# Layer-0 expert phase: pool reuse waits, PSUM bank layout, and batched loading of the row and expert tables into registers

A Trainium2 kernel in Tile, reviewed for correctness before it was run.

## The reference

~~~python
import numpy as np
import jax
import jax.numpy as jnp
def _softmax(x, axis=-1):
    return jax.nn.softmax(x, axis=axis)
def _gelu(x):
    return jax.nn.gelu(x, approximate=True)
def _silu(x):
    return jax.nn.silu(x)
def _sigmoid(x):
    return jax.nn.sigmoid(x)
def _layernorm(x, axis=-1, eps=1e-05):
    m = jnp.mean(x, axis=axis, keepdims=True)
    v = jnp.var(x, axis=axis, keepdims=True)
    return (x - m) / jnp.sqrt(v + eps)
def _scatter_add(tgt, idx, src, axis=0):
    return tgt.at[idx].add(src)
def _segment_sum(src, seg, n):
    return jax.ops.segment_sum(src, seg, n)
kernel_name = 'mk_seq_preln_d2_jaxref_r8_b7c2e4'
def setup_inputs(seed: int=0):
    np.random.seed(seed)
    _w = jnp.asarray
    def _L0_attn_setup():
        import jax, jax.numpy as jnp
        import numpy as np
        B, T = (4, 256)
        D_MODEL = 128
        N_HEADS = 8
        HEAD_DIM = 32
        KV_LRANK = 64
        def _orthogonalize_per_head(w):
            chunks = w.reshape(N_HEADS, HEAD_DIM, D_MODEL)
            def ns(m):
                A = m @ m.T
                Bm = 1.5 * jnp.eye(HEAD_DIM, dtype=m.dtype) - 0.5 * A
                return Bm @ m
            return jax.vmap(ns)(chunks).reshape(w.shape)
        key = jax.random.key(seed)
        ks = jax.random.split(key, 6)
        def lin(k, out_dim, in_dim):
            bound = 1.0 / np.sqrt(in_dim)
            return jax.random.uniform(k, (out_dim, in_dim), jnp.float32, -bound, bound)
        Wq = _orthogonalize_per_head(lin(ks[0], N_HEADS * HEAD_DIM, D_MODEL))
        return {'x': jax.random.normal(ks[1], (B, T, D_MODEL), jnp.float32), 'Wq': Wq, 'Wkv_down': lin(ks[2], KV_LRANK, D_MODEL), 'Wk_up': lin(ks[3], N_HEADS * HEAD_DIM, KV_LRANK), 'Wv_up': lin(ks[4], N_HEADS * HEAD_DIM, KV_LRANK), 'Wo': lin(ks[5], D_MODEL, N_HEADS * HEAD_DIM)}
    _L0_attn_in = _L0_attn_setup()
    def _L0_ffn_setup():
        import jax, jax.numpy as jnp
        import numpy as np
        B, S, D, E, F = (2, 128, 128, 14, 256)
        key = jax.random.key(seed)
        k0, k1, k2, k3 = jax.random.split(key, 4)
        h = jax.random.normal(k0, (B, S, D), jnp.float32)
        gate_w = jax.random.normal(k1, (E, D), jnp.float32) * 0.02
        w1 = jax.random.normal(k2, (E, D, F), jnp.float32) * (1.0 / np.sqrt(D).astype(np.float32))
        b1 = jnp.zeros((E, F), jnp.float32)
        w2 = jax.random.normal(k3, (E, F, D), jnp.float32) * (1.0 / np.sqrt(F).astype(np.float32))
        b2 = jnp.zeros((E, D), jnp.float32)
        return {'h': h, 'gate_w': gate_w, 'w1': w1, 'b1': b1, 'w2': w2, 'b2': b2}
    _L0_ffn_in = _L0_ffn_setup()
    def _L1_attn_setup():
        import jax, jax.numpy as jnp
        import numpy as np
        D_MODEL = 128
        N_HEADS = 16
        HEAD_DIM = D_MODEL // N_HEADS
        EPS = 1e-06
        def _feature_map(t):
            return jax.nn.relu(t) + EPS
        key = jax.random.key(seed)
        ks = jax.random.split(key, 5)
        b, s = (2, 256)
        x = jax.random.normal(ks[0], (b, s, D_MODEL), dtype=jnp.float32)
        scale = 1.0 / np.sqrt(D_MODEL)
        Wq = jax.random.normal(ks[1], (D_MODEL, D_MODEL), dtype=jnp.float32) * scale
        Wk = jax.random.normal(ks[2], (D_MODEL, D_MODEL), dtype=jnp.float32) * scale
        Wv = jax.random.normal(ks[3], (D_MODEL, D_MODEL), dtype=jnp.float32) * scale
        Wo = jax.random.normal(ks[4], (D_MODEL, D_MODEL), dtype=jnp.float32) * scale
        return {'x': x, 'Wq': Wq, 'Wk': Wk, 'Wv': Wv, 'Wo': Wo}
    _L1_attn_in = _L1_attn_setup()
    def _L1_ffn_setup():
        import math
        import jax, jax.numpy as jnp
        import numpy as np
        D_MODEL = 128
        D_FF = 512
        N_EXPERTS = 8
        CAPACITY_FACTOR = 1.25
        L, B = (64, 8)
        def _route(tokens, router_w):
            T = tokens.shape[0]
            E = router_w.shape[0]
            capacity = int(math.ceil(T / E * CAPACITY_FACTOR))
            logits = tokens @ router_w.T
            probs = jax.nn.softmax(logits, axis=-1)
            top1_idx = jnp.argmax(probs, axis=-1)
            top1_prob = jnp.max(probs, axis=-1)
            order = jnp.lexsort((-top1_prob, top1_idx))
            sorted_e = top1_idx[order]
            counts = jnp.bincount(top1_idx, length=E)
            start = jnp.cumsum(counts) - counts
            pos_in_group = jnp.arange(T) - start[sorted_e]
            keep_sorted = pos_in_group < capacity
            keep = jnp.zeros((T,), bool).at[order].set(keep_sorted)
            return jnp.where(keep, top1_idx, 0).astype(jnp.int32)
        key = jax.random.key(seed)
        ks = jax.random.split(key, 6)
        s_in = 1.0 / math.sqrt(D_MODEL)
        s_ff = 1.0 / math.sqrt(D_FF)
        return {'x': jax.random.normal(ks[0], (L, B, D_MODEL), dtype=jnp.float32), 'router_w': jax.random.uniform(ks[1], (N_EXPERTS, D_MODEL), minval=-s_in, maxval=s_in), 'W1': jax.random.uniform(ks[2], (N_EXPERTS, D_MODEL, D_FF), minval=-s_in, maxval=s_in), 'b1': jax.random.uniform(ks[3], (N_EXPERTS, D_FF), minval=-s_in, maxval=s_in), 'W2': jax.random.uniform(ks[4], (N_EXPERTS, D_FF, D_MODEL), minval=-s_ff, maxval=s_ff), 'b2': jax.random.uniform(ks[5], (N_EXPERTS, D_MODEL), minval=-s_ff, maxval=s_ff)}
    _L1_ffn_in = _L1_ffn_setup()
    _d = {'L0_attn_x': _L0_attn_in['x'], 'L0_attn_Wq': _L0_attn_in['Wq'], 'L0_attn_Wkv_down': _L0_attn_in['Wkv_down'], 'L0_attn_Wk_up': _L0_attn_in['Wk_up'], 'L0_attn_Wv_up': _L0_attn_in['Wv_up'], 'L0_attn_Wo': _L0_attn_in['Wo'], 'L0_ffn_gate_w': _L0_ffn_in['gate_w'], 'L0_ffn_w1': _L0_ffn_in['w1'], 'L0_ffn_b1': _L0_ffn_in['b1'], 'L0_ffn_w2': _L0_ffn_in['w2'], 'L0_ffn_b2': _L0_ffn_in['b2'], 'L1_attn_Wq': _L1_attn_in['Wq'], 'L1_attn_Wk': _L1_attn_in['Wk'], 'L1_attn_Wv': _L1_attn_in['Wv'], 'L1_attn_Wo': _L1_attn_in['Wo'], 'L1_ffn_router_w': _L1_ffn_in['router_w'], 'L1_ffn_W1': _L1_ffn_in['W1'], 'L1_ffn_b1': _L1_ffn_in['b1'], 'L1_ffn_W2': _L1_ffn_in['W2'], 'L1_ffn_b2': _L1_ffn_in['b2']}
    _x0 = _d['L0_attn_x']
    _d['L0_attn_x'] = jax.random.normal(jax.random.fold_in(jax.random.key(seed), 1), (8, 1024, 128), dtype=_x0.dtype)
    del _x0
    return _d
def reference(L0_attn_x, L0_attn_Wq, L0_attn_Wkv_down, L0_attn_Wk_up, L0_attn_Wv_up, L0_attn_Wo, L0_ffn_gate_w, L0_ffn_w1, L0_ffn_b1, L0_ffn_w2, L0_ffn_b2, L1_attn_Wq, L1_attn_Wk, L1_attn_Wv, L1_attn_Wo, L1_ffn_router_w, L1_ffn_W1, L1_ffn_b1, L1_ffn_W2, L1_ffn_b2):
    def _L0_attn_ref(x, Wq, Wkv_down, Wk_up, Wv_up, Wo):
        import jax, jax.numpy as jnp
        import numpy as np
        B, T = (4, 256)
        D_MODEL = 128
        N_HEADS = 8
        HEAD_DIM = 32
        KV_LRANK = 64
        def _orthogonalize_per_head(w):
            chunks = w.reshape(N_HEADS, HEAD_DIM, D_MODEL)
            def ns(m):
                A = m @ m.T
                Bm = 1.5 * jnp.eye(HEAD_DIM, dtype=m.dtype) - 0.5 * A
                return Bm @ m
            return jax.vmap(ns)(chunks).reshape(w.shape)
        b, t, _ = x.shape
        q = (x @ Wq.T).reshape(b, t, N_HEADS, HEAD_DIM)
        kv_latent = x @ Wkv_down.T
        k = (kv_latent @ Wk_up.T).reshape(b, t, N_HEADS, HEAD_DIM)
        v = (kv_latent @ Wv_up.T).reshape(b, t, N_HEADS, HEAD_DIM)
        scale = HEAD_DIM ** (-0.5)
        scores = jnp.einsum('bqhd,bkhd->bhqk', q, k) * scale
        attn = jax.nn.softmax(scores, axis=-1)
        out = jnp.einsum('bhqk,bkhd->bqhd', attn, v)
        out = out.reshape(b, t, N_HEADS * HEAD_DIM)
        return out @ Wo.T
    def _L0_ffn_ref(h, gate_w, w1, b1, w2, b2):
        import jax, jax.numpy as jnp
        import numpy as np
        B, S, D, E, F = (2, 128, 128, 14, 256)
        Bb, Ss, Dd = h.shape
        x = h.reshape(Bb * Ss, Dd)
        logits = x @ gate_w.T
        probs = jax.nn.softmax(logits, axis=-1)
        top2_p, top2_i = jax.lax.top_k(probs, 2)
        w = top2_p / jnp.maximum(top2_p.sum(-1, keepdims=True), 1e-10)
        hh = jnp.einsum('nd,edf->nef', x, w1) + b1
        hh = jax.nn.gelu(hh, approximate=False)
        all_out = jnp.einsum('nef,efd->ned', hh, w2) + b2
        n = jnp.arange(x.shape[0])
        out0 = all_out[n, top2_i[:, 0]]
        out1 = all_out[n, top2_i[:, 1]]
        moe_out = w[:, 0:1] * out0 + w[:, 1:2] * out1
        result = jnp.clip(x + moe_out, -100.0, 100.0).reshape(Bb, Ss, Dd)
        return result
    def _L1_attn_ref(x, Wq, Wk, Wv, Wo):
        import jax, jax.numpy as jnp
        import numpy as np
        D_MODEL = 128
        N_HEADS = 16
        HEAD_DIM = D_MODEL // N_HEADS
        EPS = 1e-06
        def _feature_map(t):
            return jax.nn.relu(t) + EPS
        b, s, _ = x.shape
        q = (x @ Wq.T).reshape(b, s, N_HEADS, HEAD_DIM)
        k = (x @ Wk.T).reshape(b, s, N_HEADS, HEAD_DIM)
        v = (x @ Wv.T).reshape(b, s, N_HEADS, HEAD_DIM)
        q = _feature_map(q).transpose(0, 2, 1, 3)
        k = _feature_map(k).transpose(0, 2, 1, 3)
        v = v.transpose(0, 2, 1, 3)
        kv = jnp.einsum('bhsd,bhsm->bhsdm', k, v)
        kv_cum = jnp.cumsum(kv, axis=2)
        out = jnp.einsum('bhsd,bhsdm->bhsm', q, kv_cum)
        k_cum = jnp.cumsum(k, axis=2)
        z = 1.0 / (jnp.einsum('bhsd,bhsd->bhs', q, k_cum) + EPS)
        out = out * z[..., None]
        out = out.transpose(0, 2, 1, 3).reshape(b, s, D_MODEL)
        return out @ Wo.T
    def _L1_ffn_ref(x, router_w, W1, b1, W2, b2):
        import math
        import jax, jax.numpy as jnp
        import numpy as np
        D_MODEL = 128
        D_FF = 512
        N_EXPERTS = 8
        CAPACITY_FACTOR = 1.25
        L, B = (64, 8)
        def _route(tokens, router_w):
            T = tokens.shape[0]
            E = router_w.shape[0]
            capacity = int(math.ceil(T / E * CAPACITY_FACTOR))
            logits = tokens @ router_w.T
            probs = jax.nn.softmax(logits, axis=-1)
            top1_idx = jnp.argmax(probs, axis=-1)
            top1_prob = jnp.max(probs, axis=-1)
            order = jnp.lexsort((-top1_prob, top1_idx))
            sorted_e = top1_idx[order]
            counts = jnp.bincount(top1_idx, length=E)
            start = jnp.cumsum(counts) - counts
            pos_in_group = jnp.arange(T) - start[sorted_e]
            keep_sorted = pos_in_group < capacity
            keep = jnp.zeros((T,), bool).at[order].set(keep_sorted)
            return jnp.where(keep, top1_idx, 0).astype(jnp.int32)
        Lx, Bx, D = x.shape
        T = Lx * Bx
        E = router_w.shape[0]
        tokens = x.reshape(T, D)
        final_e = _route(tokens, router_w)
        out = jnp.zeros_like(tokens)
        for e in range(E):
            h = jax.nn.relu(tokens @ W1[e] + b1[e])
            y = h @ W2[e] + b2[e]
            out = out + jnp.where((final_e == e)[:, None], y, 0.0)
        return out.reshape(Lx, Bx, D)
    x = L0_attn_x
    x = x + _L0_attn_ref(_layernorm(x, axis=-1), L0_attn_Wq, L0_attn_Wkv_down, L0_attn_Wk_up, L0_attn_Wv_up, L0_attn_Wo)
    x = x + _L0_ffn_ref(_layernorm(x, axis=-1), L0_ffn_gate_w, L0_ffn_w1, L0_ffn_b1, L0_ffn_w2, L0_ffn_b2)
    x = x + _L1_attn_ref(_layernorm(x, axis=-1), L1_attn_Wq, L1_attn_Wk, L1_attn_Wv, L1_attn_Wo)
    x = x + _L1_ffn_ref(_layernorm(x, axis=-1), L1_ffn_router_w, L1_ffn_W1, L1_ffn_b1, L1_ffn_W2, L1_ffn_b2)
    return x
_drawn_inputs = setup_inputs
def setup_inputs(seed=0):
    import zlib
    import numpy as np
    out = dict(_drawn_inputs(seed))
    spreads = {'L0_ffn_b1': (0.0, 0.1), 'L0_ffn_b2': (0.0, 0.1)}
    factors = {'L1_ffn_b1': 5.535, 'L1_ffn_b2': 4.466}
    for name, (base, spread) in spreads.items():
        noise = np.random.default_rng([zlib.crc32(name.encode()), seed]).standard_normal(out[name].shape)
        drawn = base * np.exp(spread * noise) if base else spread * noise
        out[name] = jnp.asarray(drawn.astype(out[name].dtype))
    for name, factor in factors.items():
        out[name] = (out[name] * factor).astype(out[name].dtype)
    return out
~~~

## The kernel before

This version passed the check below.

Parts that the change does not touch are left out, as marked.

~~~python
from contextlib import ExitStack
import concourse.bass as bass
import concourse.tile as tile
from concourse import mybir
from concourse._compat import with_exitstack
F32 = mybir.dt.float32
BF16 = mybir.dt.bfloat16
U32 = mybir.dt.uint32
AF = mybir.ActivationFunctionType
ALU = mybir.AluOpType
AX = mybir.AxisListType
PSUM = bass.MemoryType.PSUM
P = 128
NB = 8
T = 1024
D = 128
CPB = T // P
NCHUNK = NB * CPB
LN_EPS = 1e-5
HD0 = 32
SCALE0 = HD0 ** -0.5
R0 = 64
E0, F0 = 14, 256
K0 = F0 // P
CAP0 = NB * T
TW0 = 256
TI0 = TW0 // P
NT0 = 2 * NB * T // TW0 + E0
REG0 = TW0 + CAP0
ROWS0 = E0 * REG0 + TW0
B_W1, B_W2, B_B1, B_B2 = 0, F0, F0 + K0 * D, F0 + K0 * D + K0
B_END = B_B2 + D
H1, HD1 = 16, 8
VW = HD1 + 1
FEPS = 1e-6
# ... lines 36 to 39 left out
NOT_AN_EXPERT = 1000.0
BLK = 512
CPK = BLK // P
NBLK = NB * T // BLK
C_ID, C_CAUS, C_LOW, C_BD, C_HM, C_I14, C_I8, C_SCAN = 0, 128, 256, 384, 528, 532, 546, 554
C_E0 = 618
C_TW = C_E0 + E0 + 1
C_J = C_TW + CAP0 // TW0
C_END = C_J + NT0
# ... lines 49 to 54 left out
):
    nc = tc.nc
    keep = ctx.enter_context(tc.tile_pool(name="keep", bufs=1))
    stat = ctx.enter_context(tc.tile_pool(name="stat", bufs=2))
    xs = []
    for b in range(NB):
        xb = keep.tile([P, CPB, D], F32, name=f"x{b}", tag=f"x{b}")
        xs.append(xb)
    nc.sync.dma_start(out=xs[0], in_=x[0].rearrange("(c p) d -> p c d", p=P))
    cst = keep.tile([P, C_END], F32, name="cst")
    nc.scalar.dma_start(out=cst, in_=consts)
# ... lines 66 to 71 left out
    ones = keep.tile([P, P], F32, name="ones")
    nc.gpsimd.memset(ones, 1.0)
    mhalf = keep.tile([P, CPB], F32, name="mhalf")
    nc.gpsimd.memset(mhalf, -0.5)
    xT = [None] * NB
    mvs = [keep.tile([P, CPB, 2], F32, name=f"mv{b}", tag=f"mv{b}") for b in range(NB)]
    rstds = [keep.tile([P, CPB], F32, name=f"rs{b}", tag=f"rs{b}") for b in range(NB)]
    def ln_stats(b):
        st = stat.tile([P, CPB, 6], F32, name="bnst")
# ... lines 81 to 83 left out
        ve = stat.tile([P, CPB], F32, name="ve")
# ... lines 85 to 90 left out
    def ln_pieces(b, work, psum, ptag):
        xn = []
        def first():
            ln_stats(b)
            xn.append(work.tile([P, CPB, D], F32, name="xn"))
        def half(h):
            tp = psum.tile([P, CPK, P], F32, name="tp", tag=ptag)
# ... lines 98 to 101 left out
            nc.vector.tensor_copy(xT[b][:, h * BLK:(h + 1) * BLK], tp.rearrange("p c t -> p (c t)"))
        return [first, lambda: half(0), lambda: half(1)]
    def probabilities(b, w_sb, ne, psum, ptag):
        lg = psum.tile([P, CPB, ne], F32, name="lg", tag=ptag)
        for c in range(CPB):
            nc.tensor.matmul(
                lg[:, c, :], lhsT=xT[b][:, c * P:(c + 1) * P], rhs=w_sb, start=True, stop=True
            )
        shape = [P, CPB, ne]
        mx = stat.tile([P, CPB], F32, name="mx")
        nc.vector.tensor_reduce(mx, lg, AX.X, ALU.max)
        pr = stat.tile(shape, F32, name="pr", tag=f"pr{ne}")
        nc.vector.tensor_tensor(pr, lg, mx.unsqueeze(2).to_broadcast(shape), ALU.subtract)
        nc.scalar.activation(pr, pr, AF.Exp)
        sm = stat.tile([P, CPB], F32, name="sm")
        nc.vector.tensor_reduce(sm, pr, AX.X, ALU.add)
        nc.vector.reciprocal(sm, sm)
        nc.vector.tensor_tensor(pr, pr, sm.unsqueeze(2).to_broadcast(shape), ALU.mult)
        return pr
    def first_of_largest(pr, ne, indices, oh, fi=None):
        shape = [P, CPB, ne]
        pm = stat.tile([P, CPB], F32, name="pm")
        nc.vector.tensor_reduce(pm, pr, AX.X, ALU.max)
        cand = stat.tile(shape, F32, name="cand", tag=f"cand{ne}")
# ... lines 126 to 129 left out
        if fi is None:
            fi = stat.tile([P, CPB], F32, name="fi")
        nc.vector.tensor_reduce(fi, cand, AX.X, ALU.min)
        nc.vector.tensor_tensor(oh, cand, fi.unsqueeze(2).to_broadcast(shape), ALU.is_equal)
        return pm
    layer0 = ctx.enter_context(ExitStack())
    routes = layer0.enter_context(tc.tile_pool(name="routes", bufs=1))
    dram = ctx.enter_context(tc.tile_pool(name="dram", bufs=1, space=bass.MemoryType.DRAM))
    rows_in = dram.tile([ROWS0, D], F32, name="rows_in")
    rows_out = dram.tile([NT0 * TW0, D], F32, name="rows_out")
    chosen = routes.tile([P, 2, NB, CPB], F32, name="chosen")
    shares = routes.tile([P, 2, NB, CPB], F32, name="shares")
    ranks = routes.tile([P, 2, NB, CPB], F32, name="ranks")
    counts = routes.tile([P, E0], F32, name="counts")
    nc.gpsimd.memset(counts, 0.0)
    found = routes.tile([P, NB, 2, CPB], U32, name="found")
    layer0w = ctx.enter_context(ExitStack())
    blob = layer0w.enter_context(tc.tile_pool(name="blob", bufs=1)).tile([P, E0, B_END], F32, name="blob")
    with ExitStack() as ph:
        wts = ph.enter_context(tc.tile_pool(name="a_w", bufs=1))
        work = ph.enter_context(tc.tile_pool(name="a_work", bufs=2))
        stat0 = ph.enter_context(tc.tile_pool(name="a_stat", bufs=2))
        sc = ph.enter_context(tc.tile_pool(name="a_sc", bufs=6, space=PSUM))
        pvd = ph.enter_context(tc.tile_pool(name="a_pvd", bufs=1, space=PSUM))
        ph.enter_context(tc.manual_schedule(engines={mybir.EngineType.PE}))
        wkd_sb = wts.tile([P, R0], F32, name="wkd_sb")
        nc.scalar.dma_start(out=wkd_sb, in_=wkd)
        wku_sb = wts.tile([R0, 2 * P], F32, name="wku_sb")
        nc.scalar.dma_start(out=wku_sb, in_=wku)
        wq_sb = wts.tile([P, 2 * P], F32, name="wq_sb")
        nc.scalar.dma_start(out=wq_sb, in_=wq)
        wvu_sb = wts.tile([R0, 8 * HD0], F32, name="wvu_sb")
        nc.scalar.dma_start(out=wvu_sb, in_=wvu)
        wo0_sb = wts.tile([P, 2, D], F32, name="wo0_sb")
        nc.scalar.dma_start(out=wo0_sb, in_=wo0.rearrange("(g p) d -> p g d", p=P))
        gate_sb = wts.tile([P, E0], F32, name="gate_sb")
        nc.scalar.dma_start(out=gate_sb, in_=gate)
        ones_h = wts.tile([P, P], BF16, name="ones_h")
        nc.gpsimd.memset(ones_h, 1.0)
        for b in range(1, NB):
            nc.sync.dma_start(out=xs[b], in_=x[b].rearrange("(c p) d -> p c d", p=P))
        nc.sync.dma_start(out=blob, in_=blob0)
        nil = work.tile([P, TI0 * D], F32, name="nil", tag="nums")
        nc.gpsimd.memset(nil, 0.0)
        nc.gpsimd.dma_start(
            out=rows_in[:E0 * REG0, :].rearrange("(e r) d -> e r d", e=E0)[:, :TW0, :].rearrange(
                "e (p i) d -> p e (i d)", i=TI0
            ),
            in_=nil.unsqueeze(1).to_broadcast([P, E0, TI0 * D]),
        )
        nc.gpsimd.dma_start(
            out=rows_in[E0 * REG0:, :].rearrange("(p i) d -> p (i d)", i=TI0), in_=nil
        )
        kvls, vs, outs = {}, {}, {}
        qTs, kTs, nmps, nbs = {}, {}, {}, {}
        def bank(shape=(P, BLK), name="sc"):
            return sc.tile(list(shape), F32, name=name, tag="sc")
        def ln_pieces0(b, xn):
            def first():
                ln_stats(b)
                xT[b] = work.tile([P, T], F32, name="xT")
                xn.append(work.tile([P, CPB, D], F32, name="xn"))
# ... lines 192 to 196 left out
            def half(h):
# ... lines 198 to 200 left out
                nc.scalar.copy(xT[b][:, h * BLK:(h + 1) * BLK], tp.rearrange("p c t -> p (c t)"))
            return [first, lambda: half(0), lambda: half(1)]
        def prep_batch(b):
            kvls[b] = kvl = work.tile([R0, T], F32, name="kvl")
            vs[b] = v = work.tile([P, CPB, 8 * HD0], F32, name="v")
            outs[b] = work.tile([P, 2, T], F32, name="outT")
            def latent(h):
                ps = bank(name="lat")
                cols = slice(h * BLK, (h + 1) * BLK)
                nc.tensor.matmul(ps[:R0, :], lhsT=wkd_sb, rhs=xT[b][:, cols], start=True, stop=True)
                nc.scalar.copy(kvl[:, cols], ps[:R0, :])
            def values(c2):
                ps = bank((P, 2, 8 * HD0), "val")
                for i in range(2):
                    c = 2 * c2 + i
                    nc.tensor.matmul(
                        ps[:, i, :], lhsT=kvl[:, c * P:(c + 1) * P], rhs=wvu_sb, start=True, stop=True
                    )
                nc.scalar.copy(v[:, 2 * c2:2 * c2 + 2, :], ps)
            return (
                ln_pieces0(b, [])
                + [lambda h=h: latent(h) for h in range(2)]
                + [lambda c2=c2: values(c2) for c2 in range(CPB // 2)]
            )
        def prep_group(n):
            b, g = divmod(n, 2)
            qTs[n] = qT = work.tile([P, T], F32, name="qT", bufs=3)
            kTs[n] = kT = work.tile([P, T], F32, name="kT", bufs=3)
            nmps[n] = stat0.tile([P, 4, CPB, 2], F32, name="nmp")
            nbs[n] = work.tile([P, T], BF16, name="nb")
            def project(dst, w, src, h):
                cols = slice(h * BLK, (h + 1) * BLK)
                ps = bank(name="prj")
                nc.tensor.matmul(ps, lhsT=w[:, g * P:(g + 1) * P], rhs=src[b][:, cols], start=True, stop=True)
                nc.scalar.copy(dst[:, cols], ps)
            return [
                lambda dst=dst, w=w, src=src, h=h: project(dst, w, src, h)
                for h in range(2) for dst, w, src in ((qT, wq_sb, xT), (kT, wku_sb, kvls))
            ]
        def largest(n, qc, kb, hp):
            for h in (2 * hp, 2 * hp + 1):
                r = slice(32 * h, 32 * h + 32)
                ps = bank(name="big")
                nc.tensor.matmul(
                    ps, lhsT=qTs[n][r, qc * P:(qc + 1) * P], rhs=kTs[n][r, kb * BLK:(kb + 1) * BLK],
                    start=True, stop=True,
                )
                nc.vector.tensor_reduce(nmps[n][:, h, qc, kb:kb + 1], ps, AX.X, ALU.max, negate=True)
        def spread(n, qb):
            nm = stat0.tile([P, 4, CPK], F32, name="nm")
            nc.vector.tensor_reduce(nm, nmps[n][:, :, qb * CPK:(qb + 1) * CPK, :], AX.X, ALU.min)
            ps = bank(name="nmt")
            nc.tensor.transpose(ps[:4 * CPK, :P], nm.rearrange("p h c -> p (h c)"), ident)
            parts = [stat0.tile([4 * CPK, P], BF16, name=f"part{i}") for i in range(3)]
            rest = stat0.tile([4 * CPK, P], F32, name="rest_m")
# ... lines 256 to 259 left out
            for i in range(3):
                for h in range(4):
                    row = 32 * h + i
                    nc.sync.dma_start(
                        out=nbs[n][row:row + 1, qb * BLK:(qb + 1) * BLK].rearrange("o (c t) -> o c t", c=CPK),
                        in_=parts[i][CPK * h:CPK * (h + 1), :],
                    )
        def scores(n, qb, kc, hp, e):
            cols = slice(qb * BLK, (qb + 1) * BLK)
            for h in (2 * hp, 2 * hp + 1):
                r = slice(32 * h, 32 * h + 32)
                r3 = slice(32 * h, 32 * h + 3)
                st = bank(name="st")
                nc.tensor.matmul(st, lhsT=ones_h[r3, :], rhs=nbs[n][r3, cols], start=True, stop=False)
                nc.tensor.matmul(
                    st, lhsT=kTs[n][r, kc * P:(kc + 1) * P], rhs=qTs[n][r, cols], start=False, stop=True
                )
                nc.scalar.activation(e[:, h, :], st, AF.Exp, scale=SCALE0)
        vds, tops = {}, []
        def weigh(n, qb, kc, e, den):
            b, g = divmod(n, 2)
            key = (n, qb, den)
            if kc == 0:
                vds[key] = pvd.tile([P, BLK], F32, name="den" if den else "num")
# ... lines 284 to 290 left out
            if kc == CPB - 1:
                s = work.tile([P, BLK], F32, name="dens" if den else "nums")
                nc.scalar.copy(s, vds.pop(key))
                if den:
                    top = tops.pop()
                    def divide(i):
                        cols = slice(i * 64, (i + 1) * 64)
                        nc.vector.reciprocal(s[:, cols], s[:, cols])
                        nc.gpsimd.tensor_tensor(
                            outs[b][:, g, qb * BLK + i * 64:qb * BLK + (i + 1) * 64], top[:, cols], s[:, cols],
                            ALU.mult,
                        )
                    return [lambda i=i: divide(i) for i in range(BLK // 64)]
                tops.append(s)
            return []
        def finish_batch(b):
            def project(h):
# ... lines 308 to 318 left out
            def weights():
# ... lines 320 to 322 left out
                oh1 = stat0.tile(shape, F32, name="oh1")
                oh2 = stat0.tile(shape, F32, name="oh2", bufs=1)
                picked.extend((oh1, oh2))
                p1 = first_of_largest(pr, E0, i14, oh1, chosen[:, 0, b, :])
                rest = stat0.tile(shape, F32, name="rest", bufs=1)
                nc.vector.scalar_tensor_tensor(rest, oh1, -2.0, pr, ALU.mult, ALU.add)
                p2 = first_of_largest(rest, E0, i14, oh2, chosen[:, 1, b, :])
                s = stat0.tile([P, CPB], F32, name="s12")
# ... lines 331 to 335 left out
            def places():
                shape = [P, CPB, E0]
                flat = "p c e -> p (c e)"
                both = stat0.tile(shape, F32, name="rest", bufs=1)
                nc.vector.tensor_tensor(both, picked[0], picked[1], ALU.add)
                ahead = stat0.tile(shape, F32, name="ahead", bufs=1)
# ... lines 342 to 346 left out
                nc.tensor.matmul(
                    ps.rearrange(flat), lhsT=below, rhs=both.rearrange(flat), start=True, stop=False
                )
                nc.tensor.matmul(
                    ps.rearrange(flat), lhsT=ones, rhs=ahead.rearrange(flat), start=False, stop=True
                )
                at = stat0.tile([P, 2, CPB], U32, name="at")
                for k in range(2):
                    pick = stat0.tile(shape, F32, name="cand", tag=f"cand{E0}")
                    nc.vector.tensor_tensor(pick, ps, picked[k], ALU.mult)
                    nc.vector.tensor_reduce(ranks[:, k, b, :], pick, AX.X, ALU.add)
                    to = stat0.tile([P, CPB], F32, name="to")
                    nc.vector.scalar_tensor_tensor(
                        to, chosen[:, k, b, :], float(REG0), ranks[:, k, b, :], ALU.mult, ALU.add
                    )
                    nc.vector.tensor_scalar(at[:, k, :], to, float(TW0), None, ALU.add)
                for c in range(CPB):
                    for k in range(2):
# ... lines 365 to 369 left out
                        tc.add_to_no_dep_group("rows_in", ins.ins)
            return [lambda: project(0), lambda: project(1)] + ln_pieces0(b, xn) + [weights, places]
        NG = 2 * NB
        HALF = [(qb, kc, hp) for qb in range(2) for kc in range(CPB) for hp in range(2)]
        def smax_step(n, u):
            qc, kb, hp = u // 4, (u // 2) % 2, u % 2
            largest(n, qc, kb, 1 - hp)
        for piece in prep_batch(0) + prep_group(0):
            piece()
        more = prep_group(1)
        for u in range(len(HALF)):
            smax_step(0, u)
            if u % 16 == 15:
                spread(0, u // 16)
            if u % 8 == 7:
                more[u // 8]()
        weighing, dividing = None, []
        for n in range(NG):
            b, g = divmod(n, 2)
            pieces = []
            if g == 0 and b + 1 < NB:
                pieces += prep_batch(b + 1)
                late_group = n + 2
            if g == 1 and b:
                pieces += finish_batch(b - 1)
            pieces = [(p,) for p in pieces]
            if n + 2 < NG:
                pieces.append(None)
            done, queue = 0, []
            for p in pieces:
                queue += prep_group(n + 2) if p is None else list(p)
            for u, (qb, kc, hp) in enumerate(HALF):
                if hp == 0:
                    e = work.tile([P, 4, BLK], F32, name="e", bufs=3)
                scores(n, qb, kc, hp, e)
                if n + 1 < NG:
                    smax_step(n + 1, u)
                    if u % 16 == 15:
                        spread(n + 1, u // 16)
                if weighing is not None:
                    dividing += weigh(*weighing, den=hp == 1)
                if dividing:
                    dividing.pop(0)()
                if hp == 1:
                    weighing = (n, qb, kc, e)
                upto = (u + 1) * len(queue) // len(HALF)
                for piece in queue[done:upto]:
                    piece()
                done = upto
        weigh(*weighing, den=False)
        for piece in weigh(*weighing, den=True):
            piece()
        for piece in finish_batch(NB - 1):
            piece()
    with ExitStack() as ph:
        tab = ph.enter_context(tc.tile_pool(name="b_tab", bufs=1))
        work = ph.enter_context(tc.tile_pool(name="b_work", bufs=2))
        px = ph.enter_context(tc.tile_pool(name="b_px", bufs=2, space=PSUM))
        ph_ps = ph.enter_context(tc.tile_pool(name="b_ph", bufs=3, space=PSUM))
        py_ps = ph.enter_context(tc.tile_pool(name="b_py", bufs=2, space=PSUM))
        pc = ph.enter_context(tc.tile_pool(name="b_pc", bufs=1, space=PSUM))
        tot = pc.tile([P, E0], F32, name="tot")
        nc.tensor.matmul(tot, lhsT=ones, rhs=counts, start=True, stop=True)
        per = CAP0 // TW0
        grid = tab.tile([P, E0, per], F32, name="grid")
        nc.vector.tensor_tensor(
            grid, tot.unsqueeze(2).to_broadcast([P, E0, per]),
            cst[:, C_TW:C_TW + per].unsqueeze(1).to_broadcast([P, E0, per]), ALU.is_gt,
        )
        tiles = tab.tile([P, E0], F32, name="tiles")
        nc.vector.tensor_reduce(tiles, grid, AX.X, ALU.add)
        base = tab.tile([P, E0], F32, name="base")
        upto = tab.tile([P, E0], F32, name="upto")
        nc.vector.tensor_tensor_scan(upto, ones[:, :E0], tiles, 0.0, ALU.mult, ALU.add)
        jshape = [1, NT0, E0]
        past = tab.tile(jshape, F32, name="past")
        nc.vector.tensor_tensor(
            past, upto[0:1].unsqueeze(1).to_broadcast(jshape),
            cst[0:1, C_J:C_J + NT0].unsqueeze(2).to_broadcast(jshape), ALU.is_le,
        )
        ej = tab.tile([1, NT0], F32, name="ej")
        nc.vector.tensor_reduce(ej, past, AX.X, ALU.add)
        nc.vector.tensor_scalar(ej, ej, float(E0 - 1), None, ALU.min)
        exp_j = tab.tile([1, NT0], mybir.dt.int32, name="exp_j")
        nc.vector.tensor_copy(exp_j, ej)
        lead = tab.tile([P, E0 + 1], F32, name="lead")
        nc.vector.scalar_tensor_tensor(base, upto, float(-TW0), tot, ALU.mult, ALU.add)
        nc.vector.tensor_copy(lead[:, E0:], cst[:, C_E0 + E0:C_E0 + E0 + 1])
        nc.vector.tensor_tensor(lead[:, :E0], base, cst[:, C_E0:C_E0 + E0], ALU.add)
        hop = tab.tile([P, E0], F32, name="hop")
        nc.vector.tensor_tensor(hop, lead[:, 1:], lead[:, :E0], ALU.subtract)
        nc.vector.tensor_tensor(past, past, hop[0:1].unsqueeze(1).to_broadcast(jshape), ALU.mult)
        rj = tab.tile([1, NT0], F32, name="rj")
        nc.vector.tensor_reduce(rj, past, AX.X, ALU.add)
        nc.vector.scalar_tensor_tensor(rj, cst[0:1, C_J:C_J + NT0], float(TW0), rj, ALU.mult, ALU.add)
        nc.vector.tensor_scalar(rj, rj, lead[0:1, 0:1], float(E0 * REG0), ALU.add, ALU.min)
        row_j = tab.tile([1, NT0], mybir.dt.int32, name="row_j")
        nc.vector.tensor_copy(row_j, rj)
        def fetch(j):
            r = nc.sync.value_load(row_j[0:1, j:j + 1], min_val=0, max_val=ROWS0 - TW0)
            t = work.tile([P, TI0, D], F32, name="xr", bufs=6)
            nc.sync.dma_start(
                out=t, in_=rows_in[bass.ds(r, TW0), :].rearrange("(p i) d -> p i d", i=TI0)
            )
            return t
        def stage(j):
            e = nc.vector.value_load(exp_j[0:1, j:j + 1], min_val=0, max_val=E0 - 1)
            t = work.tile([P, 1, B_END], F32, name="wt", bufs=3)
            nc.vector.tensor_copy(t, blob[:, bass.ds(e, 1), :])
            return t[:, 0, :]
        def turn(t):
            ps = px.tile([P, TI0, P], F32, name="px")
            for i in range(TI0):
                nc.tensor.transpose(ps[:, i, :], t[:, i, :], ident)
            xt = work.tile([P, TW0], F32, name="xt", bufs=3)
            nc.vector.tensor_copy(xt, ps.rearrange("p i t -> p (i t)"))
            return xt
        def hidden0(w, xt):
            g = work.tile([P, K0, TW0], F32, name="g", bufs=3)
            ps = ph_ps.tile([P, K0, TW0], F32, name="ph")
            for k in range(K0):
                nc.tensor.matmul(
                    ps[:, k, :], lhsT=w[:, B_W1 + k * P:B_W1 + (k + 1) * P], rhs=xt, start=True, stop=True
                )
                nc.scalar.activation(g[:, k, :], ps[:, k, :], AF.Gelu, bias=w[:, B_B1 + k:B_B1 + k + 1])
            return g
        def output0(j, w, g):
            ps = py_ps.tile([P, TI0, D], F32, name="py")
            for i in range(TI0):
                for k in range(K0):
                    nc.tensor.matmul(
                        ps[:, i, :], lhsT=g[:, k, i * P:(i + 1) * P],
                        rhs=w[:, B_W2 + k * D:B_W2 + (k + 1) * D], start=k == 0, stop=k == K0 - 1,
                    )
            y = work.tile([P, TI0, D], F32, name="y", bufs=4)
            nc.vector.tensor_tensor(
                y, ps, w[:, B_B2:B_B2 + D].unsqueeze(1).to_broadcast([P, TI0, D]), ALU.add
            )
            nc.gpsimd.dma_start(
                out=rows_out[j * TW0:(j + 1) * TW0, :].rearrange("(p i) d -> p i d", i=TI0), in_=y
            )
        with tc.manual_schedule(
            engines={mybir.EngineType.PE, mybir.EngineType.DVE, mybir.EngineType.SP}
        ):
            made, ahead = [], [fetch(j) for j in range(4)]
            ready = [(stage(0), turn(ahead.pop(0)))]
            for j in range(NT0):
                if j + 4 < NT0:
                    ahead.append(fetch(j + 4))
                if ahead:
                    ready.append((stage(j + 1), turn(ahead.pop(0))))
                w, xt = ready.pop(0)
                made.append((j, w, hidden0(w, xt)))
                if len(made) > 1:
                    output0(*made.pop(0))
            output0(*made.pop(0))
        shape = [P, CPB, E0]
        for b in range(NB):
            for k in range(2):
                pick = work.tile(shape, F32, name="pick")
                nc.vector.tensor_tensor(
                    pick, chosen[:, k, b, :].unsqueeze(2).to_broadcast(shape),
                    cst[:, C_J:C_J + E0].unsqueeze(1).to_broadcast(shape), ALU.is_equal,
                )
                nc.vector.tensor_tensor(pick, pick, base.unsqueeze(1).to_broadcast(shape), ALU.mult)
                to = work.tile([P, CPB], F32, name="to")
                nc.vector.tensor_reduce(to, pick, AX.X, ALU.add)
                nc.vector.tensor_tensor(found[:, b, k, :], ranks[:, k, b, :], to, ALU.subtract)
    layer0w.close()
    def combine(b, work):
        got = work.tile([P, 2, CPB, D], F32, name="got")
        for c in range(CPB):
            for k in range(2):
                nc.gpsimd.indirect_dma_start(
                    out=got[:, k, c, :], out_offset=None, in_=rows_out,
                    in_offset=bass.IndirectOffsetOnAxis(ap=found[:, b, k, c:c + 1], axis=0),
                )
        acc = work.tile([P, CPB, D], F32, name="acc", bufs=1)
        for c in range(CPB):
            ln_apply(acc[:, c, :], b, c)
            for k in range(2):
                nc.vector.scalar_tensor_tensor(
                    acc[:, c, :], got[:, k, c, :], shares[:, k, b, c:c + 1], acc[:, c, :], ALU.mult, ALU.add
                )
        nc.vector.tensor_scalar(acc, acc, -100.0, 100.0, ALU.max, ALU.min)
        nc.gpsimd.tensor_tensor(xs[b], xs[b], acc, ALU.add)
    tokens = ctx.enter_context(tc.tile_pool(name="tokens", bufs=1))
    xT = [tokens.tile([P, T], F32, name=f"xT{b}", tag=f"xT{b}") for b in range(NB)]
    ohs = [keep.tile([P, CPB, E1], F32, name=f"oh{b}", tag=f"oh{b}") for b in range(NB)]
    pv = keep.tile([P, E1, NCHUNK], F32, name="pv")
    late = ctx.enter_context(tc.tile_pool(name="late", bufs=1))
    w1_sb, w2_sb = [], []
    for e in range(E1):
        t = late.tile([P, F1], F32, name=f"W1_{e}", tag=f"W1_{e}")
        nc.sync.dma_start(out=t, in_=w1b[e])
        w1_sb.append(t)
        t = late.tile([P, K1, D], F32, name=f"W2_{e}", tag=f"W2_{e}")
        nc.sync.dma_start(out=t, in_=w2b[e].rearrange("(k p) d -> p k d", p=P))
        w2_sb.append(t)
    b1_sb = late.tile([P, E1, K1], F32, name="B1_sb")
    nc.scalar.dma_start(out=b1_sb, in_=b1b)
    b2_sb = late.tile([E1, D], F32, name="B2_sb")
    nc.scalar.dma_start(out=b2_sb, in_=b2b)
    b2_0 = late.tile([P, D], F32, name="B2_0")
    nc.scalar.dma_start(out=b2_0, in_=b2b[0:1, :].to_broadcast([P, D]))
    with ExitStack() as ph:
        wts = ph.enter_context(tc.tile_pool(name="c_w", bufs=1))
        work = ph.enter_context(tc.tile_pool(name="c_work", bufs=2))
        pa = ph.enter_context(tc.tile_pool(name="c_pa", bufs=4, space=PSUM))
        po = ph.enter_context(tc.tile_pool(name="c_po", bufs=2, space=PSUM))
        pm = ph.enter_context(tc.tile_pool(name="c_pm", bufs=2, space=PSUM))
        wq_sb = wts.tile([P, D], F32, name="wq1_sb")
        nc.scalar.dma_start(out=wq_sb, in_=wq1)
        wkv_sb = wts.tile([P, 2 * D], F32, name="wkv1_sb")
        nc.scalar.dma_start(out=wkv_sb, in_=wkv1)
        wo_sb = wts.tile([P, D], F32, name="wo1_sb")
        nc.scalar.dma_start(out=wo_sb, in_=wo1)
        router_sb = wts.tile([P, E1], F32, name="router_sb")
        nc.scalar.dma_start(out=router_sb, in_=router)
        def linear_attention(b):
            for piece in ln_pieces(b, work, pm, "pm"):
                piece()
            qT = work.tile([P, T], F32, name="qT1")
            kT = work.tile([P, T], F32, name="kT1")
            for h in range(2):
                cols = slice(h * BLK, (h + 1) * BLK)
                for dst, w in ((qT, wq_sb), (kT, wkv_sb[:, :D])):
                    ps = pm.tile([P, BLK], F32, name="ps", tag="pm")
                    nc.tensor.matmul(ps, lhsT=w, rhs=xT[b][:, cols], start=True, stop=True)
                    nc.vector.tensor_scalar(dst[:, cols], ps, 0.0, FEPS, ALU.max, ALU.add)
            qm = work.tile([P, 4, T], F32, name="qm", bufs=1)
            for j in range(4):
                nc.vector.tensor_scalar(qm[:, j, :], qT, headmask[:, j:j + 1], None, ALU.mult)
            state = work.tile([P, H1 * VW], F32, name="state", bufs=3)
            nc.gpsimd.memset(state, 0.0)
            for h in range(2):
                att = work.tile([P, CPK, D], F32, name="att")
                for i in range(CPK):
                    c = h * CPK + i
                    cols = slice(c * P, (c + 1) * P)
                    ps = pm.tile([P, 2 * D], F32, name="ps", tag="pm")
                    nc.tensor.matmul(ps, lhsT=xT[b][:, cols], rhs=wkv_sb, start=True, stop=True)
                    kk = work.tile([P, D], F32, name="kk")
                    nc.vector.tensor_scalar(kk, ps[:, :D], 0.0, FEPS, ALU.max, ALU.add)
                    va = work.tile([P, H1, VW], F32, name="va")
# ... lines 615 to 618 left out
                    am = work.tile([P, H1, P], F32, name="am")
                    for g in range(4):
                        r = slice(32 * g, 32 * g + 32)
                        a = pa.tile([P, 4, P], F32, name="a")
                        nc.tensor.matmul(a, lhsT=kT[r, cols], rhs=qm[r, :, cols], start=True, stop=True)
                        nc.vector.tensor_tensor(
                            am[:, 4 * g:4 * g + 4, :], a,
                            causal.unsqueeze(1).to_broadcast([P, 4, P]), ALU.mult,
                        )
                    o = po.tile([P, H1, VW], F32, name="o")
                    nc.tensor.matmul(
                        o.rearrange("p h m -> p (h m)"), lhsT=qT[:, cols], rhs=state,
                        start=True, stop=False,
                    )
                    for hh in range(H1):
# ... lines 634 to 637 left out
                    if c < CPB - 1:
                        ps = pm.tile([P, H1 * VW], F32, name="ps", tag="pm")
                        nc.tensor.matmul(
                            ps, lhsT=kk, rhs=va.rearrange("p h m -> p (h m)"), start=True, stop=True
                        )
                        add = work.tile([P, H1 * VW], F32, name="add")
                        nc.vector.tensor_tensor(add, ps, blockdiag, ALU.mult)
                        after = work.tile([P, H1 * VW], F32, name="state", bufs=3)
                        nc.gpsimd.tensor_tensor(after, state, add, ALU.add)
                        state = after
                    z = work.tile([P, H1], F32, name="z")
# ... lines 649 to 654 left out
                tp = pm.tile([P, CPK, P], F32, name="ps", tag="pm")
                for i in range(CPK):
                    nc.tensor.transpose(tp[:, i, :], att[:, i, :], ident)
                attT = work.tile([P, CPK, P], F32, name="attT", bufs=1)
                nc.scalar.copy(attT, tp)
                py = pm.tile([P, CPK, D], F32, name="ps", tag="pm")
                for i in range(CPK):
                    nc.tensor.matmul(py[:, i, :], lhsT=attT[:, i, :], rhs=wo_sb, start=True, stop=True)
                xv = xs[b][:, h * CPK:(h + 1) * CPK, :]
                nc.vector.tensor_tensor(xv, py, xv, ALU.add)
        def route(b):
            for piece in ln_pieces(b, work, pm, "pm"):
                piece()
            pr = probabilities(b, router_sb, E1, pm, "pm")
            top = first_of_largest(pr, E1, cst[:, C_I8:C_I8 + E1], ohs[b])
            nc.vector.tensor_tensor(
                pv[:, :, b * CPB:(b + 1) * CPB].rearrange("p e c -> p c e"), ohs[b],
                top.unsqueeze(2).to_broadcast([P, CPB, E1]), ALU.mult,
            )
        combine(0, work)
# ... lines 675 to 681 left out
    with ExitStack() as ph:
        res = ph.enter_context(tc.tile_pool(name="d_res", bufs=1))
        work = ph.enter_context(tc.tile_pool(name="d_work", bufs=2))
        ph_ps = ph.enter_context(tc.tile_pool(name="d_ph", bufs=4, space=PSUM))
        py_ps = ph.enter_context(tc.tile_pool(name="d_py", bufs=2, space=PSUM))
        pc_ps = ph.enter_context(tc.tile_pool(name="d_pc", bufs=2, space=PSUM))
        ys = [res.tile([P, CPK, D], F32, name=f"y{i}", tag=f"y{i}") for i in range(NBLK)]
        y0s = [res.tile([P, CPK, D], F32, name=f"y0{i}", tag=f"y0{i}") for i in range(NBLK)]
        def hidden1(blk, e):
            b, h = divmod(blk, 2)
            g = work.tile([P, K1, BLK], F32, name="h")
            for k in range(K1):
                ps = ph_ps.tile([P, BLK], F32, name="ph")
                nc.tensor.matmul(
                    ps, lhsT=w1_sb[e][:, k * P:(k + 1) * P],
                    rhs=xT[b][:, h * BLK:(h + 1) * BLK], start=True, stop=True,
                )
                if k % 2:
                    nc.vector.tensor_scalar(g[:, k, :], ps, b1_sb[:, e, k:k + 1], 0.0, ALU.add, ALU.max)
                else:
                    nc.scalar.activation(g[:, k, :], ps, AF.Relu, bias=b1_sb[:, e, k:k + 1])
            return g
        def output1(blk, e, g):
            b, h = divmod(blk, 2)
            y = ys[blk]
            if e == 0:
                tp = py_ps.tile([P, CPK, P], F32, name="py")
                for i in range(CPK):
                    nc.tensor.transpose(tp[:E1, i, :], ohs[b][:, h * CPK + i, :], ident)
                ohT = work.tile([E1, CPK, P], F32, name="ohT", bufs=1)
                nc.vector.tensor_copy(ohT, tp[:E1])
                pb = py_ps.tile([P, CPK, D], F32, name="py")
                for i in range(CPK):
                    nc.tensor.matmul(pb[:, i, :], lhsT=ohT[:, i, :], rhs=b2_sb, start=True, stop=True)
                nc.scalar.copy(y, pb)
            py = py_ps.tile([P, CPK, D], F32, name="py")
# ... lines 718 to 733 left out
        thr = res.tile([P, E1], F32, name="thr")
        nc.vector.memset(thr, 0.0)
        cmp = res.tile(full, F32, name="cmp")
        def wide(t):
            return t.unsqueeze(2).to_broadcast(full)
        def count(t):
            n = work.tile([P, E1], F32, name="n")
            nc.vector.tensor_reduce(n, t, AX.X, ALU.add)
            ps = pc_ps.tile([P, E1], F32, name="pc", tag="pc")
            nc.tensor.matmul(ps, lhsT=ones, rhs=n, start=True, stop=True)
            return ps
        def narrow(i):
            bit = 0.5 ** i
            cand = work.tile([P, E1], F32, name="candidate")
# ... lines 748 to 750 left out
            up = work.tile([P, E1], F32, name="up")
            nc.vector.tensor_scalar(up, n, float(CAP1), bit, ALU.is_ge, ALU.mult)
            nc.vector.tensor_tensor(thr, thr, up, ALU.add)
        kept = res.tile([P, NCHUNK], F32, name="kept")
        drop = res.tile([P, NCHUNK], F32, name="drop")
        def decide():
            above = res.tile(full, F32, name="above")
            nc.vector.tensor_tensor(above, pv, wide(thr), ALU.is_gt)
            room = work.tile([P, E1], F32, name="room")
            nc.vector.tensor_scalar(room, count(above), -1.0, float(CAP1), ALU.mult, ALU.add)
            at = res.tile(full, F32, name="at")
            nc.vector.tensor_tensor(at, pv, wide(thr), ALU.is_equal)
            flat = "p e c -> p (e c)"
            before = pc_ps.tile(full, F32, name="pc", tag="pc")
            nc.tensor.matmul(before.rearrange(flat), lhsT=below, rhs=at.rearrange(flat), start=True, stop=True)
            total = pc_ps.tile(full, F32, name="pc", tag="pc")
            nc.tensor.matmul(total.rearrange(flat), lhsT=ones, rhs=at.rearrange(flat), start=True, stop=True)
            nc.vector.tensor_copy(cmp, scanmask.unsqueeze(1).to_broadcast(full))
            rank = res.tile(full, F32, name="rank")
# ... lines 770 to 783 left out
        for blk in range(NBLK):
            for e in range(E1):
                g = hidden1(blk, e)
                if last is not None:
                    output1(*last)
                last = (blk, e, g)
# ... lines 790 to 796 left out
        for blk in range(NBLK):
            b, h = divmod(blk, 2)
            for i in range(CPK):
# ... lines 800 to 807 left out
                )
            nc.sync.dma_start(
                out=out[b, h * BLK:(h + 1) * BLK, :].rearrange("(c p) d -> p c d", p=P),
                in_=xs[b][:, h * CPK:(h + 1) * CPK, :],
            )
def _constants(np):
# ... lines 814 to 822 left out
    c[:, C_SCAN:C_SCAN + NCHUNK] = np.arange(NCHUNK) > 0
    c[:, C_E0:C_E0 + E0] = np.arange(E0) * REG0 + TW0
    c[:, C_E0 + E0] = E0 * REG0
    c[:, C_TW:C_TW + CAP0 // TW0] = np.arange(CAP0 // TW0) * TW0
    c[:, C_J:C_J + NT0] = np.arange(NT0)
    return c
def kernel(**inputs):
    import numpy as np
# ... lines 831 to 833 left out
    given = {
# ... lines 835 to 841 left out
        "blob0": np.concatenate(
            [
                a["L0_ffn_w1"].transpose(1, 0, 2),
                a["L0_ffn_w2"].reshape(E0, K0, P, D).transpose(2, 0, 1, 3).reshape(P, E0, K0 * D),
                a["L0_ffn_b1"].reshape(E0, K0, P).transpose(2, 0, 1),
                np.broadcast_to(a["L0_ffn_b2"], (P, E0, D)),
            ],
# ... lines 849 to 862 left out
    for name, v in given.items():
        v = np.ascontiguousarray(v)
        arrays[f"in_{name}"] = v
        args.append(nc.dram_tensor(f"in_{name}", v.shape, mybir.dt.from_np(v.dtype), kind="ExternalInput").ap())
    args.append(nc.dram_tensor("out_x", (NB, T, D), F32, kind="ExternalOutput").ap())
    with tile.TileContext(nc) as tc:
        tile_two_layers(tc, *args)
    r = run_bass_kernel_spmd(nc, [arrays], core_ids=[0])
    return r.results[0]["out_x"]
~~~

## The change

The change aims to shorten the layer-0 expert loop. Row and expert numbers are loaded into registers six at a time, instead of one load with a bounds check per tile. Each hidden half gets its own PSUM bank, so that the second matmul need not wait for the first half's Gelu; the bank for this comes from letting `tot` share the `px` slots. The phase's pools also ask for reuse waits per tile, so that early tiles need not wait for everything left of the attention phase.

~~~diff
--- before.py
+++ after.py
@@ -421,15 +421,14 @@
             piece()
         for piece in finish_batch(NB - 1):
             piece()
     with ExitStack() as ph:
-        tab = ph.enter_context(tc.tile_pool(name="b_tab", bufs=1))
-        work = ph.enter_context(tc.tile_pool(name="b_work", bufs=2))
-        px = ph.enter_context(tc.tile_pool(name="b_px", bufs=2, space=PSUM))
-        ph_ps = ph.enter_context(tc.tile_pool(name="b_ph", bufs=3, space=PSUM))
-        py_ps = ph.enter_context(tc.tile_pool(name="b_py", bufs=2, space=PSUM))
-        pc = ph.enter_context(tc.tile_pool(name="b_pc", bufs=1, space=PSUM))
-        tot = pc.tile([P, E0], F32, name="tot")
+        tab = ph.enter_context(tc.tile_pool(name="b_tab", bufs=1, reuse_waits="tile"))
+        work = ph.enter_context(tc.tile_pool(name="b_work", bufs=2, reuse_waits="tile"))
+        px = ph.enter_context(tc.tile_pool(name="b_px", bufs=2, space=PSUM, reuse_waits="tile"))
+        ph_ps = ph.enter_context(tc.tile_pool(name="b_ph", bufs=4, space=PSUM, reuse_waits="tile"))
+        py_ps = ph.enter_context(tc.tile_pool(name="b_py", bufs=2, space=PSUM, reuse_waits="tile"))
+        tot = px.tile([P, E0], F32, name="tot", tag="px")
         nc.tensor.matmul(tot, lhsT=ones, rhs=counts, start=True, stop=True)
         per = CAP0 // TW0
         grid = tab.tile([P, E0, per], F32, name="grid")
         nc.vector.tensor_tensor(
@@ -464,17 +463,32 @@
         nc.vector.scalar_tensor_tensor(rj, cst[0:1, C_J:C_J + NT0], float(TW0), rj, ALU.mult, ALU.add)
         nc.vector.tensor_scalar(rj, rj, lead[0:1, 0:1], float(E0 * REG0), ALU.add, ALU.min)
         row_j = tab.tile([1, NT0], mybir.dt.int32, name="row_j")
         nc.vector.tensor_copy(row_j, rj)
+        LOADED = 6
+        def looked_up(table, engine, top):
+            held = {}
+            def value(j):
+                if j not in held:
+                    n = min(LOADED, NT0 - j)
+                    _, values = nc.values_load_multi_w_load_instructions(
+                        table[0:1, j:j + n], engines=[engine], min_val=0, max_val=top,
+                        skip_runtime_bounds_check_because="the table is clamped where it is made",
+                    )
+                    held.update(zip(range(j, j + n), values))
+                return held.pop(j)
+            return value
+        row_of = looked_up(row_j, mybir.EngineType.SP, E0 * REG0)
+        expert_of = looked_up(exp_j, mybir.EngineType.DVE, E0 - 1)
         def fetch(j):
-            r = nc.sync.value_load(row_j[0:1, j:j + 1], min_val=0, max_val=ROWS0 - TW0)
+            r = row_of(j)
             t = work.tile([P, TI0, D], F32, name="xr", bufs=6)
             nc.sync.dma_start(
                 out=t, in_=rows_in[bass.ds(r, TW0), :].rearrange("(p i) d -> p i d", i=TI0)
             )
             return t
         def stage(j):
-            e = nc.vector.value_load(exp_j[0:1, j:j + 1], min_val=0, max_val=E0 - 1)
+            e = expert_of(j)
             t = work.tile([P, 1, B_END], F32, name="wt", bufs=3)
             nc.vector.tensor_copy(t, blob[:, bass.ds(e, 1), :])
             return t[:, 0, :]
         def turn(t):
@@ -485,14 +499,14 @@
             nc.vector.tensor_copy(xt, ps.rearrange("p i t -> p (i t)"))
             return xt
         def hidden0(w, xt):
             g = work.tile([P, K0, TW0], F32, name="g", bufs=3)
-            ps = ph_ps.tile([P, K0, TW0], F32, name="ph")
             for k in range(K0):
+                ps = ph_ps.tile([P, TW0], F32, name="ph")
                 nc.tensor.matmul(
-                    ps[:, k, :], lhsT=w[:, B_W1 + k * P:B_W1 + (k + 1) * P], rhs=xt, start=True, stop=True
-                )
-                nc.scalar.activation(g[:, k, :], ps[:, k, :], AF.Gelu, bias=w[:, B_B1 + k:B_B1 + k + 1])
+                    ps, lhsT=w[:, B_W1 + k * P:B_W1 + (k + 1) * P], rhs=xt, start=True, stop=True
+                )
+                nc.scalar.activation(g[:, k, :], ps, AF.Gelu, bias=w[:, B_B1 + k:B_B1 + k + 1])
             return g
         def output0(j, w, g):
             ps = py_ps.tile([P, TI0, D], F32, name="py")
             for i in range(TI0):
~~~

## The check

The check is the build for the chip, then a run in the instruction-level simulator with its race detector on. The run must end, and the outputs must be finite and agree with the reference within bounds. The ways it can end:

A. it passes
B. a data race: two accesses to the same memory (SBUF, PSUM or DRAM) that nothing orders, a PSUM bank conflict among them
C. a semaphore race: a wait that different increments can meet, or an increment or clear that is not ordered with a wait and can change what the wait sees
D. deadlock or hang: instructions wait on each other for ever, whether the build finds the cycle, the simulator stops, or the run times out
E. NaN or inf turns up in an output or on the way
F. wrong values: finite, but they differ from the reference by more than the check allows
G. a read of memory that was never written or still holds another tile's data, or an access out of bounds
H. the build refuses the kernel: no space, an operand or instruction that the hardware rules do not allow, or a check of the builder such as low-precision accumulation
I. the chip stops the program with an error

## The review, before the run

**PSUM space.** `px` has 2 slots, `ph` 4 and `py` 2, and each tile fits one 2 KiB bank: `px` is 2·128 fp32, `ph` 256 and `py` 2·128. The total is 8 of 8 banks.

This needs `tot`, with `tag="px"`, to share the tag of `px.tile([P, TI0, P], F32, name="px")`. The default tag must therefore be the name. The last phase supports this: `py_ps` tiles named "py" are bound to `tp`, `pb` and `py`. Tags by variable would need 6 banks there beside 4 and 2, and that version built.

**`tot` in the shared slot.** The PE writes it, and DVE reads it in `grid` and `base`. Both reads are ancestors of `row_j` (`base` → `lead` → `rj`), hence of `fetch(0)` and `turn(0)`. With two slots, `turn(0)` takes the other one and `turn(1)` takes `tot`'s after its readers. No later work needs `tot`, so no slot cycle forms.

**`ph` banks.** Each trip writes two tiles, and ACT reads each once. Tile k of trip j reuses the slot from trip j−2. The PE order is `turn(j+1)`, `hidden0(j)`, `output0(j-1)`, and ACT needs only a `g` slot. `g` has 3 slots and at most two are pending, so `g(j)` waits for `output0(j-3)`, which was issued in trip j−2. There is no cycle. Each matmul is a closed group with `start=True, stop=True`, alone in its bank, so no written-bits are shared. ACT reads one bank while the PE writes another, which satisfies the bank rule of the Trainium skill's PSUM page.

**`wt` and `xr`.** `stage(3)` needs `w0` free, and `output0(0)` was issued one trip earlier on both PE and DVE. `fetch` runs at most five tiles ahead over six slots. Both are as before.

**Register batches.** NT0 = 64 + 14 = 78, which is 13 batches of 6 with no remainder. Each j is requested once and in order by both `fetch` and `stage`, so `held.pop(j)` never misses. A batch is loaded only when the previous six have been popped and used, so about six values live per engine plus address temporaries. SP and DVE are in manual order, so a new load cannot pass an earlier use. `row_of` is used only on SP and `expert_of` only on DVE, matching the `engines` argument.

**Bounds.** `E0 * REG0` equals the former `ROWS0 - TW0`. `rj` is clamped with `ALU.min` to that value, and `ej` to `E0 - 1`. Neither goes below 0. The previous version loaded the same numbers under declared limits, so dropping the runtime check opens no access outside `rows_in` or `blob`.

**Reuse waits.** `reuse_waits="tile"` narrows what a new tile waits for to the old tiles at its address. PSUM slots are whole banks in both phases, so partial overlap inside a bank does not arise. The risk is an ordering that the broader pool wait supplied by accident. The candidate is the scatter into `rows_in`, whose DMAs sit in `add_to_no_dep_group("rows_in", ...)`. `fetch` is outside that group and reads `rows_in`, so it must still depend on every scatter. If the tracker missed that dependency, this change could expose a race.

**Numerics.** The matmuls, Gelu, bias and accumulation order are the same. `hop`, `rj` and `found` are untouched.

**Least trust.** First is the `nc.values_load_multi_w_load_instructions` call: its keyword names, its two-part result, the permitted count per load, and register pressure. A mismatch would stop the build. Second is the `rows_in` ordering under the narrower waits. The code shows nothing against either; the call is written for one row of n contiguous int32 values, and the dependency on `row_j` or `exp_j` is visible through the access pattern.

Chances: A 74%, B 7%, C 2%, D 4%, E 1%, F 2%, G 2%, H 7%, I 1%.

Forecast: A

## The result

The version passed the check. It also gave the right result on a Trainium2 chip.

## Which parts matter

Each of these was run through the same check:

- the change without its part at lines 425 to 431 (from `tab = ph.enter_context(tc.tile_pool(name="b_tab", bufs=1))`) of the kernel before: passed the check
- the change without its part at lines 489 to 494 (from `ps = ph_ps.tile([P, K0, TW0], F32, name="ph")`) of the kernel before: passed the check

## Why

**What the runs decide.** The whole version passed. It also passed without the pool part, with `ph` back at three slots, `tot` in its own pool and no `reuse_waits`. It passed without the `hidden0` part, with both halves in one bank and four such slots. So neither part is needed for a right result and neither spoils it. The register loading was never taken out alone; only the runs as a whole cover it.

**PSUM space.** `px` has two slots, `ph` four and `py` two, each padded to a bank: 8 of 8. The slip would be leaving `tot` on a tag of its own in `px`. That tag would take two more banks, ten in all, and the build would have no room.

**`tot` in a `px` slot.** Its readers are `grid` and `base`, which feed `rj` and then `row_j`. `turn(0)` follows `fetch(0)`, which needs `row_j`, so both reads are done before the first transpose. The slip would be a DVE reader of `tot` placed after the loop but inside the `manual_schedule` region: `tot` would then hold one of the two `px` slots through the whole loop.

**`hidden0`.** Two tiles per trip over four slots means that trip j reuses the slots of trip j−2, whose readers are the two Gelu activations of that trip. Each matmul is a closed group, `start=True, stop=True`. Clearing written-bits therefore cannot harm a half that is still being read; the run with both halves in one bank agrees. A `start=False` on the second half would have broken this, because in its own bank it would add onto old data wherever the written-bits are still set from an earlier trip.

**`g` and `wt`, three slots each.** `hidden0(j)` needs the `g` of j−3, read by `output0(j-3)`, which was issued in trip j−2. `stage(j+1)` in trip j needs the `wt` of j−2, last read by `output0(j-2)`, issued in trip j−1. The holder stands before the waiter in code each time.

**Register batches.** NT0 is 2·8·1024/256 + 14 = 78, which is 13 loads of six. `fetch` and `stage` ask for 0 to 77 once each, in order. A new load happens only when `held` is empty, and SP and DVE keep code order. A table asked for an index that is not in `held` while other values still are would reload from that index and hold more values at once.

**Bounds without the runtime check.** The rows of a used tile start at e·REG0 + TW0 + tot_e − TW0·(upto_e − j). Since `tiles` is tot_e/256 rounded up, that is never below e·REG0. Fourteen experts share 16384 rows, so at most 77 tiles are used and j = 77 is always spare. Its unclamped row is E0·REG0 + 77·256, far past `rows_in`. The `ALU.min` on `rj` brings it to `E0 * REG0`, where the last TW0 rows are written from `nil`. Its expert number is 14, cut to 13 by the clamp on `ej`. Both clamps act on every run. Dropping either one together with the runtime check would give an access out of bounds.

**Order on `rows_in`.** The scatters are in a no-dep group, and `fetch` reads what they write. The runs with and without `reuse_waits="tile"` passed with the race detector on. That fits `fetch` waiting for the scatters by its own dependency, not through the pools.

**Not settled.** What `reuse_waits="tile"` relaxes inside the builder is not shown. Neither is how the load call allots and frees registers, nor the most values one call may load. No timing was given, so no gain in speed is shown.

## On a chip

This version also gave the right result on a Trainium2 chip. The Trainium skill's page "SBUF — State Buffer" says that a start address held in a register is not checked for alignment by the build. By the code, `blob[:, bass.ds(e, 1), :]` steps whole rows of fp32 and so stays on a multiple of four bytes.

## The review in hindsight

The forecast was right. The deciding steps were the bank count ("The total is 8 of 8 banks"), the placing of both readers of `tot` before `turn(0)`, and the count of 13 batches of six used in order on one engine each.

One step was thinner than it should have been. "Neither goes below 0" was stated without working `rj` out, although the change removes the runtime check that had guarded it. The lines for `base`, `lead` and `hop` are printed and show the lower bound. The lines for `grid`, `tiles` and `upto`, with two picks for each of 8192 tokens, also show that tile 77 is always spare, so the clamps are load-bearing and not a formality.

The two places named as least trusted, the load call and the order on `rows_in`, were fair doubts; the printed code could not close them, and the runs showed no fault at either.

## What to carry to other kernels

When a change drops a runtime bounds check on a register index, work out both ends of the table from the code that makes it, spare entries included, and find the clamp that holds them. When a tile moves into another pool's slots, recount the banks per tag and check that its last reader comes before the slot's next writer. When values are loaded in batches, check that the consumer asks for each index once and in order, on the engine whose registers hold them.
